# A change to a kernel

A Trainium2 kernel in Tile for eight cores. Each change is traced through the code before it is run; then its result is given, and at the end why.

## The reference

~~~python
import numpy as np
import jax
import jax.numpy as jnp
def _softmax(x, axis=-1):
    return jax.nn.softmax(x, axis=axis)
def _gelu(x):
    return jax.nn.gelu(x, approximate=True)
def _silu(x):
    return jax.nn.silu(x)
def _sigmoid(x):
    return jax.nn.sigmoid(x)
def _layernorm(x, axis=-1, eps=1e-05):
    m = jnp.mean(x, axis=axis, keepdims=True)
    v = jnp.var(x, axis=axis, keepdims=True)
    return (x - m) / jnp.sqrt(v + eps)
def _scatter_add(tgt, idx, src, axis=0):
    return tgt.at[idx].add(src)
def _segment_sum(src, seg, n):
    return jax.ops.segment_sum(src, seg, n)
kernel_name = 'mk_macaron_d1_jaxref_r8_fc11b5'
def setup_float32(seed: int=0):
    np.random.seed(seed)
    _w = jnp.asarray
    def _L0_attn_setup():
        import math
        import jax, jax.numpy as jnp
        import numpy as np
        EMBED_DIM = 128
        NUM_HEADS = 16
        HEAD_DIM = EMBED_DIM // NUM_HEADS
        def _xavier(key, fan_in, fan_out):
            lim = math.sqrt(6.0 / (fan_in + fan_out))
            return jax.random.uniform(key, (fan_out, fan_in), jnp.float32, -lim, lim)
        key = jax.random.key(0)
        kx, kq, kk, kv, ko = jax.random.split(key, 5)
        B, L = (4, 256)
        x = jax.random.normal(kx, (B, L, EMBED_DIM), jnp.float32)
        return {'x': x, 'wq': _xavier(kq, EMBED_DIM, EMBED_DIM), 'bq': jnp.zeros((EMBED_DIM,), jnp.float32), 'wk': _xavier(kk, EMBED_DIM, EMBED_DIM), 'bk': jnp.zeros((EMBED_DIM,), jnp.float32), 'wv': _xavier(kv, EMBED_DIM, EMBED_DIM), 'bv': jnp.zeros((EMBED_DIM,), jnp.float32), 'wo': _xavier(ko, EMBED_DIM, EMBED_DIM), 'bo': jnp.zeros((EMBED_DIM,), jnp.float32)}
    _L0_attn_in = _L0_attn_setup()
    def _L0_ffn_setup():
        import jax, jax.numpy as jnp
        import numpy as np
        EMB = 128
        FF = 4 * EMB
        def _ternary(w):
            scale = jnp.maximum(jnp.mean(jnp.abs(w)), 1e-08)
            w_t = jnp.clip(jnp.round(w / scale), -1.0, 1.0)
            return w + jax.lax.stop_gradient(w_t - w)
        key = jax.random.key(0)
        kx, k1, k2, kb1, kb2 = jax.random.split(key, 5)
        x = jax.random.normal(kx, (4, 256, EMB), dtype=jnp.float32)
        lim1 = 1.0 / np.sqrt(EMB)
        lim2 = 1.0 / np.sqrt(FF)
        W1 = jax.random.uniform(k1, (FF, EMB), jnp.float32, -lim1, lim1)
        b1 = jax.random.uniform(kb1, (FF,), jnp.float32, -lim1, lim1)
        W2 = jax.random.uniform(k2, (EMB, FF), jnp.float32, -lim2, lim2)
        b2 = jax.random.uniform(kb2, (EMB,), jnp.float32, -lim2, lim2)
        return {'x': x, 'W1': W1, 'b1': b1, 'W2': W2, 'b2': b2}
    _L0_ffn_in = _L0_ffn_setup()
    _d = {'L0_attn_x': _L0_attn_in['x'], 'L0_attn_wq': _L0_attn_in['wq'], 'L0_attn_bq': _L0_attn_in['bq'], 'L0_attn_wk': _L0_attn_in['wk'], 'L0_attn_bk': _L0_attn_in['bk'], 'L0_attn_wv': _L0_attn_in['wv'], 'L0_attn_bv': _L0_attn_in['bv'], 'L0_attn_wo': _L0_attn_in['wo'], 'L0_attn_bo': _L0_attn_in['bo'], 'L0_ffn_W1': _L0_ffn_in['W1'], 'L0_ffn_b1': _L0_ffn_in['b1'], 'L0_ffn_W2': _L0_ffn_in['W2'], 'L0_ffn_b2': _L0_ffn_in['b2']}
    _x0 = _d['L0_attn_x']
    _d['L0_attn_x'] = jax.random.normal(jax.random.fold_in(jax.random.key(0), 1), (16, 512, 128), dtype=_x0.dtype)
    del _x0
    return _d
def reference_float32(L0_attn_x, L0_attn_wq, L0_attn_bq, L0_attn_wk, L0_attn_bk, L0_attn_wv, L0_attn_bv, L0_attn_wo, L0_attn_bo, L0_ffn_W1, L0_ffn_b1, L0_ffn_W2, L0_ffn_b2):
    def _L0_attn_ref(x, wq, bq, wk, bk, wv, bv, wo, bo):
        import math
        import jax, jax.numpy as jnp
        import numpy as np
        EMBED_DIM = 128
        NUM_HEADS = 16
        HEAD_DIM = EMBED_DIM // NUM_HEADS
        def _xavier(key, fan_in, fan_out):
            lim = math.sqrt(6.0 / (fan_in + fan_out))
            return jax.random.uniform(key, (fan_out, fan_in), jnp.float32, -lim, lim)
        B, L, D = x.shape
        H, Dh = (NUM_HEADS, HEAD_DIM)
        def proj(w, b):
            return (jnp.einsum('bld,ed->ble', x, w) + b).reshape(B, L, H, Dh).transpose(0, 2, 1, 3)
        q, k, v = (proj(wq, bq), proj(wk, bk), proj(wv, bv))
        scale = 1.0 / math.sqrt(H)
        scores = jnp.einsum('bhqd,bhkd->bhqk', q, k) * scale
        attn = jax.nn.softmax(scores, axis=-1)
        out = jnp.einsum('bhqk,bhkd->bhqd', attn, v)
        out = out.transpose(0, 2, 1, 3).reshape(B, L, D)
        return jnp.einsum('bld,ed->ble', out, wo) + bo
    def _L0_ffn_ref(x, W1, b1, W2, b2):
        import jax, jax.numpy as jnp
        import numpy as np
        EMB = 128
        FF = 4 * EMB
        def _ternary(w):
            scale = jnp.maximum(jnp.mean(jnp.abs(w)), 1e-08)
            w_t = jnp.clip(jnp.round(w / scale), -1.0, 1.0)
            return w + jax.lax.stop_gradient(w_t - w)
        h = jnp.einsum('bsd,fd->bsf', x, _ternary(W1)) + b1
        h = jax.nn.gelu(h, approximate=False)
        out = jnp.einsum('bsf,df->bsd', h, _ternary(W2)) + b2
        return out
    x = L0_attn_x
    x = x + 0.5 * _L0_ffn_ref(_layernorm(x, axis=-1), L0_ffn_W1, L0_ffn_b1, L0_ffn_W2, L0_ffn_b2)
    x = x + _L0_attn_ref(_layernorm(x, axis=-1), L0_attn_wq, L0_attn_bq, L0_attn_wk, L0_attn_bk, L0_attn_wv, L0_attn_bv, L0_attn_wo, L0_attn_bo)
    x = x + 0.5 * _L0_ffn_ref(_layernorm(x, axis=-1), L0_ffn_W1, L0_ffn_b1, L0_ffn_W2, L0_ffn_b2)
    return x
_drawn_inputs = setup_float32
def setup_float32(seed=0):
    import zlib
    import numpy as np
    out = dict(_drawn_inputs(seed))
    spreads = {'L0_attn_bq': (0.0, 0.8),
     'L0_attn_bk': (0.0, 2.0),
     'L0_attn_bv': (0.0, 0.8),
     'L0_attn_bo': (0.0, 2.0)}
    factors = {'L0_attn_wq': 8.0,
     'L0_attn_wk': 8.0,
     'L0_attn_wv': 8.0,
     'L0_attn_wo': 8.0,
     'L0_ffn_b1': 8.0,
     'L0_ffn_b2': 64.0}
    for name, (base, spread) in spreads.items():
        noise = np.random.default_rng([zlib.crc32(name.encode()), seed]).standard_normal(out[name].shape)
        drawn = base * np.exp(spread * noise) if base else spread * noise
        out[name] = jnp.asarray(drawn.astype(out[name].dtype))
    for name, factor in factors.items():
        out[name] = (out[name] * factor).astype(out[name].dtype)
    return out
def setup_inputs():
    return {k: jnp.asarray(v).astype(jnp.bfloat16) for k, v in setup_float32(0).items()}
def reference(**inputs):
    out = reference_float32(**{k: v.astype(jnp.float32) for k, v in inputs.items()})
    return jax.tree.map(lambda v: v.astype(jnp.bfloat16), out)
~~~

## The kernel

This version passes the check below.

~~~python
import concourse.bass as bass
import concourse.tile as tile
from concourse import mybir
from concourse.masks import make_identity
F32 = mybir.dt.float32
F16 = mybir.dt.float16
U32 = mybir.dt.uint32
I32 = mybir.dt.int32
U16 = mybir.dt.uint16
BF16 = mybir.dt.bfloat16
ALU = mybir.AluOpType
ACT = mybir.ActivationFunctionType
AX = mybir.AxisListType
MS = 64.0
SHIFT = 60.0
ZMAX = 1e33
def input_shard_spec():
    return {"L0_attn_x": (("core_a", "core_b", "hbm"), None, None)}
def kernel(tc, ins, outs):
    nc = tc.nc
    x, out = ins["L0_attn_x"], outs[0]
    NB = x.shape[0]
    E = mybir.EngineType
    with (
        tc.tile_pool(name="const", bufs=1) as cp,
        tc.tile_pool(name="work", bufs=2) as wp,
        tc.tile_pool(name="pp", bufs=7) as pp,
        tc.tile_pool(name="psS", bufs=2, space=bass.MemoryType.PSUM) as psS,
        tc.tile_pool(name="psM", bufs=3, space=bass.MemoryType.PSUM) as psM,
        tc.manual_schedule(engines={E.PE, E.Activation, E.DVE, E.Pool}),
    ):
        xin = [cp.tile([128, 4, 128], BF16, name=f"xin{b}") for b in range(NB)]
        xv = [x[b].rearrange("(p c) d -> p c d", c=4) for b in range(NB)]
        w1 = cp.tile([128, 4, 128], BF16, name="w1")
        w2 = cp.tile([128, 512], BF16, name="w2")
        wl = {n: cp.tile([128, 128], BF16, name=n) for n in ("wq", "wk", "wv", "wo")}
        b1b = cp.tile([128, 4], BF16, name="b1b")
        b2b = cp.tile([128, 128], BF16, name="b2b")
        bob = cp.tile([128, 128], BF16, name="bob")
        brow = cp.tile([1, 1, 128], BF16, name="brow")
        bvc = cp.tile([128, 1], BF16, name="bvc")
        nc.scalar.dma_start(out=w1[:], in_=ins["L0_ffn_W1"].rearrange("(p c) d -> p c d", c=4))
        nc.sync.dma_start(out=xin[0][:], in_=xv[0])
        nc.sync.dma_start(out=w2[:], in_=ins["L0_ffn_W2"][:, :])
        nc.scalar.preload_act_table_set("gelu_and_others")
        nc.scalar.dma_start(out=xin[1][:], in_=xv[1])
        nc.sync.dma_start(out=b1b[:], in_=ins["L0_ffn_b1"].rearrange("(p c) -> p c", c=4))
        nc.sync.dma_start(out=b2b[:], in_=ins["L0_ffn_b2"][:].partition_broadcast(128))
        for n in ("wk", "wq", "wv", "wo"):
            nc.sync.dma_start(out=wl[n][:], in_=ins["L0_attn_" + n][:, :])
        nc.sync.dma_start(out=brow[:, 0, :], in_=ins["L0_attn_bq"].rearrange("(o e) -> o e", o=1))
        nc.sync.dma_start(out=bvc[:], in_=ins["L0_attn_bv"].rearrange("(e o) -> e o", o=1))
        nc.sync.dma_start(out=bob[:], in_=ins["L0_attn_bo"][:].partition_broadcast(128))
        idb = cp.tile([128, 128], BF16, name="idb")
        make_identity(nc, idb[:])
        nhalf = cp.tile([128, 4], F32, name="nhalf")
        nc.gpsimd.memset(nhalf[:], -0.5)
        wqk = cp.tile([128, 2, 2, 8, 16], BF16, name="wqk")
        nc.vector.memset(wqk[:].rearrange("p a g j i -> p (a g j i)").bitcast(U32), 0)
        nmax = []
        for i in range(2):
            t = cp.tile([128, 2, 16, 16], BF16, name=f"nmax{i}")
            nc.vector.memset(t[:].rearrange("p a h i -> p (a h i)").bitcast(U32), 0)
            nmax.append(t)
        onesf = cp.tile([128, 128], F32, name="onesf")
        nc.vector.memset(onesf[:], 1.0 / 65536.0)
        c256 = cp.tile([128, 128], BF16, name="c256")
        nc.vector.memset(c256[:], 1.0 / 256.0)
        c128 = cp.tile([128, 128], BF16, name="c128")
        nc.vector.memset(c128[:], 1.0 / 128.0)
        browp = cp.tile([1, 3, 16, 16], F16, name="browp")
        nc.vector.memset(browp[:].rearrange("p a h i -> p (a h i)").bitcast(U32), 0)
        idh = cp.tile([128, 128], F16, name="idh")
        nc.gpsimd.tensor_copy(out=idh[:], in_=idb[:])
        vx = cp.tile([128, NB * 16, 4, 9], F16, name="vx")
        nc.gpsimd.memset(vx[:, :, :, 8:9], 1.0)
        kt = []
        for b in range(NB):
            t = cp.tile([128, 4, 16, 16], F16, name=f"kt{b}")
            nc.gpsimd.memset(t[:].rearrange("p c h i -> p (c h i)").bitcast(U32), 0)
            kt.append(t)
        negm = cp.tile([128, 1], F16, name="negm")
        nc.gpsimd.memset(negm[:], -1.0 / 512.0)
        def stats(st, xs, c):
            nc.vector.bn_stats(out=st[:, c, :], in_=xs[:, c, :])
        def rstd(mv, st, rs, c0, n):
            for c in range(c0, c0 + n):
                nc.vector.bn_aggr(out=mv[:, c, :], in_=st[:, c, :])
            nc.gpsimd.tensor_scalar(out=rs[:, c0 : c0 + n], in0=mv[:, c0 : c0 + n, 1], scalar1=1.0, scalar2=1e-5, op0=ALU.mult, op1=ALU.add)
            nc.gpsimd.tensor_tensor(out=rs[:, c0 : c0 + n], in0=rs[:, c0 : c0 + n], in1=nhalf[:, :n], op=ALU.pow)
        def ln_tiles(n, tag):
            return [wp.tile([128, n, k] if k else [128, n], F32, tag=f"{tag}{nm}", name=nm) for nm, k in (("st", 6), ("mv", 2), ("rs", 0))]
        def ln_stats(xs, n, tag):
            st, mv, rs = ln_tiles(n, tag)
            for c0 in range(0, n, 2):
                stats(st, xs, c0)
                stats(st, xs, c0 + 1)
                rstd(mv, st, rs, c0, 2)
            return mv, rs
        def normalize(xs, n, tag, mv, rs, eng):
            xn = wp.tile([128, n, 128], F16, tag=tag + "xn", name="xn")
            for c in range(n):
                eng.tensor_scalar(out=xn[:, c, :], in0=xs[:, c, :], scalar1=mv[:, c, 0:1], scalar2=rs[:, c : c + 1],
                                  op0=ALU.subtract, op1=ALU.mult)
            return xn
        def turn(xn, n):
            ptt = psM.tile([128, n, 128], F16, tag="A", name="ptt")
            for c in range(n):
                nc.tensor.transpose(ptt[:, c, :], xn[:, c, :], idh[:])
            return ptt
        def ln_apply(xs, n, tag, mv, rs, xT=None):
            ptt = turn(normalize(xs, n, tag, mv, rs, nc.vector), n)
            if xT is None:
                xT = cp.tile([128, n, 128], F16, name=tag + "xT")
            nc.vector.tensor_copy(out=xT[:], in_=ptt[:])
            return xT
        def hidden(xT, n, tag):
            hs = wp.tile([128, 4, n, 128], F16, tag=tag + "h", name="hs")
            per = 8 // n
            for cc in range(4 // per if per < 4 else 1):
                ph = psS.tile([128, per if per < 4 else 4, n * 128], F32, tag="S", name="ph")
                k = min(per, 4)
                for i in range(k):
                    nc.tensor.matmul(out=ph[:, i, :], lhsT=w1T[:, cc * k + i, :], rhs=xT.rearrange("p n t -> p (n t)"), start=True, stop=True)
                for i in range(k):
                    c = cc * k + i
                    nc.scalar.activation(out=hs[:, c].rearrange("p n t -> p (n t)"), in_=ph[:, i, :], func=ACT.Gelu, bias=b1f[:, c : c + 1])
            return hs
        def project_out(hs, n, py, resid):
            nc.tensor.matmul(out=py[:], lhsT=c256[:], rhs=b2b[:].unsqueeze(1).to_broadcast([128, n, 128]), start=True, stop=False)
            if resid is not None:
                nc.tensor.matmul(out=py[:], lhsT=idb[:], rhs=resid, start=False, stop=False)
            for c in range(4):
                for t in range(n):
                    nc.tensor.matmul(out=py[:, t, :], lhsT=hs[:, c, t, :], rhs=w2T[:, c, :], start=False, stop=(c == 3 and t == n - 1))
        wsum = cp.tile([128, 2], F32, name="wsum")
        thr = cp.tile([128, 2], F32, name="thr")
        nthr = cp.tile([128, 2], F32, name="nthr")
        def tern_sum(w, i, name):
            junk = cp.tile([128, 512], BF16, name=name + "j")
            nc.scalar.activation(out=junk[:], in_=w, func=ACT.Abs, accum_out=wsum[:, i : i + 1])
            pm = psM.tile([128, 512], F32, tag="A", name="pm")
            nc.tensor.matmul(out=pm[:, 0:1], lhsT=onesf[:], rhs=wsum[:, i : i + 1], start=True, stop=True)
            return pm
        def tern_cut(w, i, val, name, pm):
            nc.vector.tensor_scalar(out=thr[:, i : i + 1], in0=pm[:, 0:1], scalar1=1e-8, scalar2=0.5, op0=ALU.max, op1=ALU.mult)
            nc.vector.tensor_scalar(out=nthr[:, i : i + 1], in0=thr[:, i : i + 1], scalar1=-1.0, scalar2=None, op0=ALU.mult)
            pos = cp.tile([128, 512], BF16, name=name + "p")
            nc.vector.tensor_scalar(out=pos[:], in0=w, scalar1=thr[:, i : i + 1], scalar2=val, op0=ALU.is_gt, op1=ALU.mult)
            neg = cp.tile([128, 512], BF16, name=name + "n")
            nc.vector.tensor_scalar(out=neg[:], in0=w, scalar1=nthr[:, i : i + 1], scalar2=val, op0=ALU.is_lt, op1=ALU.mult)
            t = cp.tile([128, 512], BF16, name=name + "t")
            nc.vector.tensor_tensor(out=t[:], in0=pos[:], in1=neg[:], op=ALU.subtract)
            return t
        w1f = w1[:].rearrange("p c d -> p (c d)")
        mv0, rs0 = ln_stats(xin[0], 4, "l10")
        pm1 = tern_sum(w1f, 0, "t1")
        pm2 = tern_sum(w2[:], 1, "t2")
        st1, mv1, rs1 = ln_tiles(4, "l11")
        for c in range(4):
            stats(st1, xin[1], c)
        t1 = tern_cut(w1f, 0, 1.0, "t1", pm1)
        w1T = cp.tile([128, 4, 128], F16, name="w1T")
        pt = psM.tile([128, 4, 128], BF16, tag="A", name="pt1")
        for c in range(4):
            nc.tensor.transpose(pt[:, c, :], t1[:, c * 128 : (c + 1) * 128], idb[:])
        nc.scalar.copy(out=w1T[:], in_=pt[:])
        b1f = cp.tile([128, 4], F32, name="b1f")
        nc.gpsimd.tensor_copy(out=b1f[:], in_=b1b[:])
        xn0 = normalize(xin[0], 4, "l10", mv0, rs0, nc.vector)
        ptt = turn(xn0, 4)
        rstd(mv1, st1, rs1, 0, 4)
        xT1 = [cp.tile([128, 4, 128], F16, name=f"l1{b}xT") for b in range(NB)]
        nc.vector.tensor_copy(out=xT1[0][:], in_=ptt[:])
        hs0 = hidden(xT1[0][:], 4, "f")
        t2 = tern_cut(w2[:], 1, 0.5, "t2", pm2)
        xn1 = normalize(xin[1], 4, "l11", mv1, rs1, nc.vector)
        w2T = cp.tile([128, 4, 128], F16, name="w2T")
        pt = psM.tile([128, 4, 128], BF16, tag="A", name="pt2")
        t2v = t2[:].rearrange("d (p c) -> d c p", c=4)
        for c in range(4):
            nc.tensor.transpose(pt[:, c, :], t2v[:, c, :], idb[:])
        nc.vector.tensor_copy(out=w2T[:], in_=pt[:])
        pt = psM.tile([128, 4, 128], BF16, tag="A", name="pt3")
        for i, n in enumerate(("wq", "wk", "wv", "wo")):
            nc.tensor.transpose(pt[:, i, :], wl[n][:], idb[:])
        for i in range(2):
            nc.vector.tensor_scalar(
                out=wqk[:, i, :, :, 0:8],
                in0=pt[:, i, :].rearrange("p (g j i) -> p g j i", g=2, j=8),
                scalar1=0.25 if i == 0 else 1.0, scalar2=None, op0=ALU.mult,
            )
        wkvo = cp.tile([128, 3, 128], BF16, name="wkvo")
        nc.vector.tensor_copy(out=wkvo[:], in_=pt[:, 1:4, :])
        ptt = turn(xn1, 4)
        nc.vector.tensor_copy(out=xT1[1][:], in_=ptt[:])
        ids = cp.tile([128, 128], BF16, name="ids")
        nc.gpsimd.tensor_scalar(out=ids[:], in0=idb[:], scalar1=1.0 / MS, scalar2=0.0, op0=ALU.mult, op1=ALU.add)
        one1 = cp.tile([1, 1], F16, name="one1")
        nc.gpsimd.memset(one1[:], 1.0)
        nc.gpsimd.tensor_scalar(out=browp[:, 0, :, 0:8], in0=brow[:, 0, :].rearrange("p (h i) -> p h i", h=16),
                                scalar1=0.25, scalar2=0.0, op0=ALU.mult, op1=ALU.add)
        nc.gpsimd.memset(browp[:, 1, :, 8:9], MS)
        nc.gpsimd.memset(browp[:, 2, :, 8:9], -SHIFT / MS)
        pb = psM.tile([128, 512], F32, tag="A", name="pb")
        for i in range(3):
            for g in range(2):
                nc.tensor.matmul(out=pb[:, i * 2 + g : i * 2 + g + 1], lhsT=browp[:, i, g * 8 : g * 8 + 8, :].rearrange("p j i -> p (j i)"),
                                 rhs=one1[:], start=True, stop=True)
        bqk = cp.tile([128, 6], F32, name="bqk")
        nc.vector.tensor_copy(out=bqk[:], in_=pb[:, 0:6])
        mask = cp.tile([128, 8], F32, name="mask")
        nc.vector.tensor_reduce(out=mask[:], in_=idb[:].rearrange("p (j i) -> p j i", j=8), axis=AX.X, op=ALU.add)
        py0 = psM.tile([128, 4, 128], F32, tag="po", bufs=1, name="py0")
        project_out(hs0, 4, py0, xin[0][:])
        mv, rs = ln_stats(py0, 4, "l20")
        bvb = cp.tile([128, 128], BF16, name="bvb")
        nc.gpsimd.tensor_copy(out=bvb[:], in_=bvc[:].to_broadcast([128, 128]))
        hs1 = hidden(xT1[1][:], 4, "f")
        nc.scalar.preload_act_table_set("exp_and_others")
        py1 = psM.tile([128, 4, 128], F32, tag="A", name="py1")
        project_out(hs1, 4, py1, xin[1][:])
        xn = normalize(py0, 4, "l20", mv, rs, nc.vector)
        x1 = [cp.tile([128, 4, 128], F32, name=f"x1_{b}") for b in range(NB)]
        nc.scalar.copy(out=x1[0][:], in_=py0[:])
        kT = [cp.tile([128, 2, 512], F16, name=f"k{b}") for b in range(NB)]
        kBD = cp.tile([128, NB * 16, 512], F16, name="kBD")
        kS = cp.tile([128, NB * 16, 128], F16, name="kS")
        qA = cp.tile([128, NB * 2, 512], F16, name="qA")
        xTs = [cp.tile([128, 4, 128], F16, name=f"xT2{b}") for b in range(NB)]
        xTc = [cp.tile([128, 4, 128], F16, name=f"xTc{b}") for b in range(NB)]
        def center(b, xn):
            pm = psM.tile([128, 512], F32, tag="A", name="pmean")
            for c in range(4):
                nc.tensor.matmul(out=pm[:, 0:1], lhsT=xn[:, c, :], rhs=negm[:], start=(c == 0), stop=(c == 3))
            nxb = wp.tile([128, 1], F32, tag="nxb", name="nxb")
            nc.vector.tensor_copy(out=nxb[:], in_=pm[:, 0:1])
            return nxb
        def project(b, i, g, on_act):
            dst = (qA[:, 2 * b + g, :], kT[b][:, g, :])[i]
            src = (xTs, xTc)[i][b]
            pq = psM.tile([128, 512], F32, tag="A", name="pq")
            nc.tensor.matmul(out=pq[:], lhsT=wqk[:, i, g].rearrange("p j i -> p (j i)"),
                             rhs=src[:].rearrange("p n t -> p (n t)"), start=True, stop=True)
            bias = bqk[:, i * 2 + g : i * 2 + g + 1]
            if on_act:
                nc.scalar.activation(out=dst, in_=pq[:], func=ACT.Identity, bias=bias)
            else:
                nc.vector.tensor_scalar(out=dst, in0=pq[:], scalar1=bias, scalar2=None, op0=ALU.add)
        def spread(b, h, eng):
            eng.tensor_scalar(out=kBD[:, 16 * b + h, :], in0=kT[b][:, h // 8, :], scalar1=mask[:, h % 8 : h % 8 + 1], scalar2=0.0, op0=ALU.mult, op1=ALU.add)
        def key_rows(b, on_act):
            pk = psM.tile([128, 4, 128], F32, tag="A", name="pk")
            for c in range(4):
                nc.tensor.matmul(out=pk[:, c, :], lhsT=xTc[b][:, c, :], rhs=wkvo[:, 0, :], start=True, stop=True)
            sq = wp.tile([128, 4, 16, 8], F32, tag="sq", name="sq")
            src = pk[:].rearrange("p c (h i) -> p c h i", h=16)
            if on_act:
                nc.scalar.activation(out=sq[:].rearrange("p c h i -> p c (h i)"), in_=pk[:], func=ACT.Square)
                for c in range(4):
                    nc.scalar.copy(out=kt[b][:, c, :, 0:8], in_=src[:, c])
            else:
                nc.vector.tensor_copy(out=kt[b][:, :, :, 0:8], in_=src)
                nc.gpsimd.tensor_tensor(out=sq[:], in0=kt[b][:, :, :, 0:8], in1=kt[b][:, :, :, 0:8], op=ALU.mult)
            return sq
        def select(b, sq):
            k = kt[b]
            n = wp.tile([128, 4, 16], F32, tag="n", name="n")
            nc.vector.tensor_reduce(out=n[:], in_=sq[:], axis=AX.X, op=ALU.add)
            yield
            m = wp.tile([128, 2, 16], U16, tag="m", name="m")
            nc.vector.tensor_tensor(out=m[:], in0=n[:, 2:4], in1=n[:, 0:2], op=ALU.is_gt)
            n2 = wp.tile([128, 2, 16], F32, tag="n2", name="n2")
            nc.vector.tensor_tensor(out=n2[:], in0=n[:, 2:4], in1=n[:, 0:2], op=ALU.max)
            nc.vector.copy_predicated(out=k[:, 0:2, :, 0:8], mask=m[:].unsqueeze(3).to_broadcast([128, 2, 16, 8]), data=k[:, 2:4, :, 0:8])
            yield
            m2 = wp.tile([128, 16], U16, tag="m2", name="m2")
            nc.vector.tensor_tensor(out=m2[:], in0=n2[:, 1], in1=n2[:, 0], op=ALU.is_gt)
            nc.vector.copy_predicated(out=k[:, 0, :, 0:8], mask=m2[:].unsqueeze(2).to_broadcast([128, 16, 8]), data=k[:, 1, :, 0:8])
            yield
            ptt = psM.tile([128, 2, 128], F16, tag="A", name="pks")
            for g in range(2):
                nc.tensor.transpose(ptt[:, g, :], k[:, 0, 8 * g : 8 * g + 8, :].rearrange("p j i -> p (j i)"), idh[:])
            ks = wp.tile([128, 2, 128], F16, tag="ks", name="ks")
            nc.vector.tensor_copy(out=ks[:], in_=ptt[:])
            return ks
        def spread_s(b, ks, h, eng):
            eng.tensor_scalar(out=kS[:, 16 * b + h, :], in0=ks[:, h // 8, :], scalar1=mask[:, h % 8 : h % 8 + 1], scalar2=0.0, op0=ALU.mult, op1=ALU.add)
        def values(b, on_act):
            pv = psM.tile([128, 4, 128], F32, tag="A", name="pv")
            for c in range(4):
                nc.tensor.matmul(out=pv[:, c, :], lhsT=xTs[b][:, c, :], rhs=wkvo[:, 1, :], start=True, stop=True)
            for c in range(4):
                src = pv[:, c].rearrange("p (h i) -> p h i", h=16)
                dst = vx[:, 16 * b : 16 * b + 16, c, 0:8]
                if on_act:
                    nc.scalar.copy(out=dst, in_=src)
                else:
                    nc.vector.tensor_copy(out=dst, in_=src)
        units = [(b, qh) for b in range(NB) for qh in range(2)]
        LAST = units[-1]
        items = [(u, h) for u in units for h in range(16)]
        qBt, pos_, Ps = {}, {}, {}
        x2 = {u: cp.tile([128, 2, 128], F32, name=f"x2{i}") for i, u in enumerate(units)}
        xT3t = [cp.tile([128, 4, 128], F16, name=f"xT3{b}") for b in range(NB)]
        xT3 = {(b, qh): xT3t[b][:, 2 * qh : 2 * qh + 2, :] for b, qh in units}
        zmax = cp.tile([128, 4], F32, name="zmax")
        def search(u, h):
            b, qh = u
            nm = nmax[units.index(u) % 2]
            for qc in range(2):
                c = qh * 2 + qc
                pa = psM.tile([128, 4, 128], F32, tag="A", name="pa")
                nc.tensor.matmul(out=pa[:], lhsT=qA[:, 2 * b + h // 8, c * 128 : c * 128 + 128], rhs=kS[:, 16 * b + h : 16 * b + h + 4, :], start=True, stop=True)
                nc.vector.tensor_reduce(out=nm[:, qc, h : h + 4, 8], in_=pa[:], axis=AX.X, op=ALU.max, negate=True)
        def shifted(u, g, heads):
            b, qh = u
            nm = nmax[units.index(u) % 2]
            pq = psM.tile([128, 256], F32, tag="A", name="pqB")
            for qc in range(2):
                nc.tensor.matmul(out=pq[:, qc * 128 : qc * 128 + 128], lhsT=nm[:, qc, 8 * g : 8 * g + 8, :].rearrange("p j i -> p (j i)"),
                                 rhs=ids[:], start=True, stop=True)
            t = wp.tile([128, 256], F16, tag="qB", bufs=4, name="qB")
            nc.vector.scalar_tensor_tensor(out=t[:], in0=pq[:], scalar=bqk[:, 4 + g : 5 + g], in1=qA[:, 2 * b + g, qh * 256 : qh * 256 + 256],
                                           op0=ALU.add, op1=ALU.add)
            for h in heads:
                qBt[u, h] = t
        def scores(u, h):
            b, qh = u
            s = psS.tile([128, 4, 256], F32, tag="S", name="s")
            for kc in range(4):
                nc.tensor.matmul(out=s[:, kc, :], lhsT=kBD[:, 16 * b + h, kc * 128 : kc * 128 + 128], rhs=qBt[u, h][:], start=True, stop=True)
            P = pp.tile([128, 4, 256], BF16, tag="P", name="P")
            nc.scalar.activation(out=P[:], in_=s[:], func=ACT.Exp)
            Ps[u, h] = P
        def weigh(u, h):
            b, qh = u
            if h == 0:
                pos_[u] = psM.tile([128, 2, 16, 9], F32, tag="po", bufs=1, name="po")
            for qc in range(2):
                for kc in range(4):
                    nc.tensor.matmul(out=pos_[u][:, qc, h, :], lhsT=Ps[u, h][:, kc, qc * 128 : qc * 128 + 128],
                                     rhs=vx[:, 16 * b + h, kc, :], start=(kc == 0), stop=(kc == 3))
        def finish(u, po, check):
            b, qh = u
            i = units.index(u)
            rz = wp.tile([128, 2, 16], F32, tag="rz", name="rz")
            nc.vector.reciprocal(out=rz[:], in_=po[:, :, :, 8])
            on = wp.tile([128, 2, 16, 8], F16, tag="on", name="on")
            nc.vector.tensor_tensor(out=on[:], in0=po[:, :, :, 0:8], in1=rz[:].unsqueeze(3).to_broadcast([128, 2, 16, 8]), op=ALU.mult)
            if check:
                nc.vector.tensor_reduce(out=zmax[:, i : i + 1], in_=po[:, :, :, 8], axis=AX.XY, op=ALU.max)
            yield
            ptt = psM.tile([128, 2, 128], F16, tag="A", name="pot")
            for qc in range(2):
                nc.tensor.transpose(ptt[:, qc, :], on[:, qc].rearrange("p h i -> p (h i)"), idh[:])
            oT = wp.tile([128, 2, 128], F16, tag="oT", name="oT")
            nc.vector.tensor_copy(out=oT[:], in_=ptt[:])
            yield
            pz = psM.tile([128, 2, 128], F32, tag="A", name="pz")
            nc.tensor.matmul(out=pz[:], lhsT=c128[:], rhs=bob[:].unsqueeze(1).to_broadcast([128, 2, 128]), start=True, stop=False)
            nc.tensor.matmul(out=pz[:], lhsT=bvb[:], rhs=wkvo[:, 2, :].unsqueeze(1).to_broadcast([128, 2, 128]), start=False, stop=False)
            for qc in range(2):
                nc.tensor.matmul(out=pz[:, qc, :], lhsT=oT[:, qc, :], rhs=wkvo[:, 2, :], start=False, stop=(qc == 1))
            nc.vector.tensor_tensor(out=x2[u][:], in0=pz[:], in1=x1[b][:, qh * 2 : qh * 2 + 2, :], op=ALU.add)
            yield
            st, mv, rs = ln_tiles(2, "l3")
            for c in range(2):
                stats(st, x2[u], c)
            rstd(mv, st, rs, 0, 2)
            yield
            xn = normalize(x2[u], 2, "l3", mv, rs, nc.vector if u == LAST else nc.gpsimd)
            yield
            if u != LAST:
                yield
            ptt = turn(xn, 2)
            nc.vector.tensor_copy(out=xT3[u], in_=ptt[:])
        def prepare(b):
            st, mv, rs = ln_tiles(4, f"l2{b}")
            for c in range(4):
                stats(st, x1[b], c)
                yield
            rstd(mv, st, rs, 0, 4)
            yield
            xn = normalize(x1[b], 4, f"l2{b}", mv, rs, nc.gpsimd)
            yield
            yield
            yield
            ptt = turn(xn, 4)
            yield
            nxb = center(b, xn)
            nc.vector.tensor_copy(out=xTs[b][:], in_=ptt[:])
            yield
            nc.vector.tensor_scalar(out=xTc[b][:], in0=xTs[b][:], scalar1=nxb[:, 0:1], scalar2=None, op0=ALU.add)
            yield
            sq = key_rows(b, False)
            yield
            project(b, 1, 0, True)
            yield
            yield
            t = select(b, sq)
            for _ in range(3):
                next(t)
                yield
            try:
                next(t)
            except StopIteration as e:
                ks = e.value
            project(b, 0, 0, True)
            for h in range(8):
                spread_s(b, ks, h, nc.gpsimd)
            yield
            project(b, 1, 1, True)
            for h in range(8, 16):
                spread_s(b, ks, h, nc.gpsimd)
            yield
            project(b, 0, 1, True)
            yield
            for h in range(16):
                spread(b, h, nc.gpsimd)
            values(b, False)
        nm2 = cp.tile([128, 4, 8, 16], BF16, name="nm2")
        nc.gpsimd.memset(nm2[:].rearrange("p c h i -> p (c h i)").bitcast(U32), 0)
        def redo(us):
            pall = cp.tile([128, NB * 16, 4, 9], F32, name="pall")
            qs = cp.tile([128, 512], F16, name="qs")
            qc_ = cp.tile([128, 512], F16, name="qc_")
            kc_ = cp.tile([128, 512], F16, name="kc_")
            vc = cp.tile([128, 4, 9], F16, name="vc")
            mx = cp.tile([128, 4], BF16, name="mx")
            Pr = cp.tile([128, 4, 512], BF16, name="Pr")
            bs = sorted({b for b, _ in us})
            with tc.For_i(2 * bs[0], 2 * bs[-1] + 2, 1) as bg:
                nc.vector.tensor_copy(out=qc_[:], in_=qA[:, bass.ds(bg, 1), :].rearrange("p o k -> p (o k)"))
                with tc.For_i(0, 8, 1) as j:
                    nc.vector.tensor_copy(out=kc_[:], in_=kBD[:, bass.ds(bg * 8 + j, 1), :].rearrange("p o k -> p (o k)"))
                    for qc in range(4):
                        pa = psM.tile([128, 512], F32, tag="A", name="ra")
                        nc.tensor.matmul(out=pa[:], lhsT=qc_[:, qc * 128 : qc * 128 + 128], rhs=kc_[:], start=True, stop=True)
                        nc.vector.tensor_reduce(out=mx[:, qc : qc + 1], in_=pa[:], axis=AX.X, op=ALU.max, negate=True)
                    nc.vector.tensor_copy(out=nm2[:, :, bass.ds(j, 1), 8], in_=mx[:].unsqueeze(2))
                pq = psM.tile([128, 512], F32, tag="A", name="rqB")
                for qc in range(4):
                    nc.tensor.matmul(out=pq[:, qc * 128 : qc * 128 + 128], lhsT=nm2[:, qc].rearrange("p j i -> p (j i)"),
                                     rhs=ids[:], start=True, stop=True)
                nc.vector.tensor_tensor(out=qs[:], in0=pq[:], in1=qc_[:], op=ALU.add)
                with tc.For_i(0, 8, 1) as j:
                    nc.vector.tensor_copy(out=kc_[:], in_=kBD[:, bass.ds(bg * 8 + j, 1), :].rearrange("p o k -> p (o k)"))
                    nc.vector.tensor_copy(out=vc[:], in_=vx[:, bass.ds(bg * 8 + j, 1), :, :].rearrange("p o c i -> p (o c) i"))
                    for half in range(2):
                        s = psS.tile([128, 2, 512], F32, tag="S", name="rs")
                        for i in range(2):
                            kc = half * 2 + i
                            nc.tensor.matmul(out=s[:, i, :], lhsT=kc_[:, kc * 128 : kc * 128 + 128], rhs=qs[:], start=True, stop=True)
                        nc.scalar.activation(out=Pr[:, half * 2 : half * 2 + 2, :], in_=s[:], func=ACT.Exp)
                    po = psM.tile([128, 4, 9], F32, tag="A", name="rpo")
                    for qc in range(4):
                        for kc in range(4):
                            nc.tensor.matmul(out=po[:, qc, :], lhsT=Pr[:, kc, qc * 128 : qc * 128 + 128], rhs=vc[:, kc, :],
                                             start=(kc == 0), stop=(kc == 3))
                    nc.vector.tensor_copy(out=pall[:, bass.ds(bg * 8 + j, 1), :, :].rearrange("p o c i -> p (o c) i"), in_=po[:])
            for b, qh in us:
                for _ in finish((b, qh), pall[:, 16 * b : 16 * b + 16, qh * 2 : qh * 2 + 2, :].rearrange("p h c i -> p c h i"), False):
                    pass
        def flagged(i, n):
            big = wp.tile([128, n], F32, tag=f"big{i}", name="big")
            nc.vector.tensor_scalar(out=big[:], in0=zmax[:, i : i + n], scalar1=ZMAX, scalar2=None, op0=ALU.is_gt)
            pf = psM.tile([128, 512], F32, tag="A", name="pf")
            nc.tensor.matmul(out=pf[0:1, 0:n], lhsT=one_col[:], rhs=big[:], start=True, stop=True)
            flag = wp.tile([1, 1], I32, tag=f"flag{i}", name="flag")
            nc.vector.tensor_reduce(out=flag[:], in_=pf[0:1, 0:n], axis=AX.X, op=ALU.max)
            return flag
        def guard(flag, us):
            v = nc.values_load(flag[0:1, 0:1], skip_runtime_bounds_check_because="only compared with zero")
            with tc.If(v > 0, preferred_fallthrough_block=False):
                redo(us)
        one_col = cp.tile([128, 1], F32, name="one_col")
        nc.gpsimd.memset(one_col[:], 1.0)
        ptt = turn(xn, 4)
        nxb = center(0, xn)
        nc.vector.tensor_copy(out=xTs[0][:], in_=ptt[:])
        nc.vector.tensor_scalar(out=xTc[0][:], in0=xTs[0][:], scalar1=nxb[:, 0:1], scalar2=None, op0=ALU.add)
        sq = key_rows(0, True)
        project(0, 0, 0, False)
        project(0, 1, 0, True)
        sel = select(0, sq)
        next(sel)
        next(sel)
        next(sel)
        spread(0, 0, nc.vector)
        spread(0, 1, nc.vector)
        try:
            next(sel)
        except StopIteration as e:
            ks = e.value
        for h in range(8):
            spread_s(0, ks, h, nc.vector)
        plan = []
        blocks = [(units[0], range(0, 4)), (units[0], range(4, 8)), (units[0], range(8, 16))]
        blocks += [(u, range(g * 8, g * 8 + 8)) for u in units[1:] for g in range(2)]
        due = None
        for u, hs_ in blocks:
            for h in hs_[::4]:
                plan.append((search, (u, h), 4))
                if due is not None:
                    plan.append(due)
                    due = None
            due = (shifted, (u, hs_[0] // 8, hs_), 0)
        plan.append(due)
        nxt = 0
        def ahead():
            nonlocal nxt
            fn, args, n = plan.pop(0)
            fn(*args)
            nxt += n
        def target(k):
            return min(64, k + 14 if k > 3 else (8, 12, 12, 16)[k])
        ahead()
        plan.insert(0, plan.pop(1))
        ahead()
        spread(0, 2, nc.vector)
        spread(0, 3, nc.vector)
        ahead()
        project(0, 1, 1, True)
        project(0, 0, 1, False)
        for h in range(4, 8):
            spread(0, h, nc.gpsimd)
        for h in range(8, 16):
            spread_s(0, ks, h, nc.gpsimd)
        for h in range(8, 16):
            spread(0, h, nc.gpsimd)
        nc.scalar.copy(out=x1[1][:], in_=py1[:])
        background = [prepare(1)]
        late = None
        ffn2 = []
        mine = {}
        ov = out.rearrange("(r b) (p c) d -> b p r c d", b=NB, c=4)
        def send(b, c0, n, py, x2s):
            m = cp.tile([128, n, 128], BF16, name=f"mine{b}{c0}")
            for i, t in enumerate(x2s):
                nc.vector.tensor_tensor(out=m[:, 2 * i : 2 * i + 2, :], in0=py[:, 2 * i : 2 * i + 2, :], in1=t[:], op=ALU.add)
            every = cp.tile([128, 8, n * 128], BF16, name=f"every{b}{c0}")
            with tc.collective(replica_groups=[list(range(8))], shared_outs=[every[:]], sems=1) as cc:
                (recv,) = cc.sems
                cc.remote_dma_broadcast_einops(every[:], m[:].rearrange("p n d -> p (n d)"), remote_sem=recv, repeat="R p f -> S p R f")
                cc.wait_inc(recv, 16, acquire=[every[:]])
            nc.sync.dma_start(out=ov[b][:, :, c0 : c0 + n, :], in_=every[:].rearrange("p r (c d) -> p r c d", c=n))
        def second():
            flag = flagged(0, 3)
            yield
            yield
            guard(flag, units[:3])
            yield
            nc.scalar.preload_act_table_set("gelu_and_others")
            hs = hidden(xT3t[0][:], 4, "f")
            hs2 = hidden(xT3[(1, 0)], 2, "f2")
            nc.scalar.preload_act_table_set("exp_and_others")
            yield
            py = psM.tile([128, 4, 128], F32, tag="A", name="py")
            project_out(hs, 4, py, None)
            send(0, 0, 4, py, [x2[(0, 0)], x2[(0, 1)]])
            yield
            py = psM.tile([128, 2, 128], F32, tag="A", name="py")
            project_out(hs2, 2, py, None)
            send(1, 0, 2, py, [x2[(1, 0)]])
        waiting = []
        hold = 0
        for k, (u, h) in enumerate(items):
            scores(u, h)
            waiting.append((u, h))
            while plan and (nxt < target(k) or (plan[0][2] == 0 and nxt - target(k) <= 0)):
                ahead()
            if k == 1:
                values(0, True)
            if background:
                try:
                    next(background[0])
                except StopIteration:
                    background.pop(0)
            if hold:
                hold -= 1
                continue
            for _ in range(2):
                if len(waiting) > 2:
                    pu, ph = waiting.pop(0)
                    weigh(pu, ph)
                    if ph == 15:
                        t = finish(pu, pos_[pu], True)
                        next(t)
                        background.insert(0, t)
                        if pu == units[2]:
                            background.append(second())
                        hold = 2
                        break
        for pu, ph in waiting:
            weigh(pu, ph)
        for t in background:
            for _ in t:
                pass
        nc.scalar.preload_act_table_set("gelu_and_others")
        t = finish(LAST, pos_[LAST], True)
        next(t)
        flag = flagged(3, 1)
        for _ in t:
            pass
        guard(flag, [LAST])
        hs = hidden(xT3[LAST], 2, "f2")
        py = psM.tile([128, 2, 128], F32, tag="A", name="py")
        project_out(hs, 2, py, None)
        send(1, 2, 2, py, [x2[LAST]])
~~~

## The check

Each version is built for the chip and then run in the instruction-level simulator with its race detector on. The run must end, and the outputs must be finite and agree with the reference within bounds. A version can fail by a data race, a semaphore race, a deadlock, NaN or inf, wrong values, a read of memory that it has not written, or a refusal by the build. The simulator fills memory that was never written with NaN and refuses most reads of bytes that still belong to an earlier tile. Tile gives a tile its slot at its first write; tiles of one tag take their slots in the order in which the code first writes them, while other ready work may be reordered; a deadlock over slots is found when the kernel is built.

## Change 1, to the kernel above

~~~diff
--- before.py
+++ after.py
@@ -12,7 +12,7 @@
 ACT = mybir.ActivationFunctionType
 AX = mybir.AxisListType
 MS = 64.0
-SHIFT = 60.0
+SHIFT = -90.0
 ZMAX = 1e33
 def input_shard_spec():
     return {"L0_attn_x": (("core_a", "core_b", "hbm"), None, None)}
~~~

### Trace

1. The diff has one hunk: `SHIFT = 60.0` becomes `SHIFT = -90.0`. It reaches one line, `nc.gpsimd.memset(browp[:, 2, :, 8:9], -SHIFT / MS)`, which now writes +1.40625 instead of -0.9375. No buffer, bank, tag, shape, semaphore or instruction is added or removed.

2. Is the constant representable? 90/64 = 1.40625 is exact in F16. `pb` columns 4 and 5 receive it through `one1`, and `bqk` copies them in F32. On partitions 16j+8, `bqk[:, 4+g]` is therefore 1.40625 and on all others 0. Nothing is lost here.

3. Where does it enter the scores? `shifted` forms `qB = pq + bqk[:, 4+g] + qA`. On row 16j+8, `pq` holds `nm` times `ids`, that is -max/64. `qA` is 0 there, because `wqk` has zeros in columns 8..15 and `browp[:, 0]` is 0 at index 8. The key side has 64 on that row from `browp[:, 1, :, 8:9] = MS`, carried through `kT` and the masked `kBD`. The score is thus q·k - max_sub - SHIFT: formerly s - max_sub - 60, now s - max_sub + 90.

4. What is max_sub? `search` takes the maximum over the 128 keys in `kS`, one chosen from each group of four by `select`. Those keys are among the 512 in `kBD`, since both come from `xTc` times the wk weights. `kS` has a zero on row 8 because `kt` was cleared there. So in every query row at least one key has s - max_sub near 0, and keys outside the subset can only lie higher.

5. How near to 0? The weights wq and wk carry a factor 8: entries reach about 1.22 with variance about 0.5, so q before scaling and k have spread near 8. After 0.25 a score has spread around 45, and row maxima are of order 100 to 200. `nm` is BF16, so its rounding error is at most about 0.5 at that size. The F16 rounding of `qB` near 2, times 64, adds less than 0.1. The exponent argument for the winning key is then about 89.4 or more.

6. First trip: `scores(units[0], 0)`. `nc.scalar.activation(out=P[:], in_=s[:], func=ACT.Exp)` sees arguments near 90. The FP32 limit is exp(88.72) = 3.4e38, while exp(90) is 1.2e39. `P` is BF16 with the same exponent range, so it receives inf in practically every query column. With SHIFT at 60 the same key gave exp(-60), about 9e-27.

7. What follows downstream? `weigh` for h = 0 sums `P` times `vx`; column 8 has ones, giving inf, and value columns with both signs give inf - inf = NaN. In `finish`, `rz` = 1/inf = 0, and `on` = inf·0 or NaN·0 is NaN. Then `oT`, `pz`, `x2`, the statistics and `xT3` all become NaN for that unit.

8. Does the guard rescue the output? `zmax` reads column 8, inf, which exceeds `ZMAX`, so `big` is 1 and `flag` is positive. `guard(flag, units[:3])` precedes `hidden(xT3t[0]...)`, and `guard(flag, [LAST])` precedes the last `hidden`. `redo` works from `qA`, `kBD` and `vx`, which no inf touches, and `qs = pq + qc_` contains no SHIFT. It uses the maximum over all 512 keys, so its arguments are near 0. `finish(..., False)` rewrites `x2` and `xT3`. The second feed-forward would then see finite data, and the broadcast rows could be right.

9. So does an intermediate inf matter? By step 8 the output may be finite, yet inf is written by ScalarE at the first Exp, and NaN by VectorE from the first `finish`. The check counts a non-finite value met on the way as well as one in an output, and these precede any branch into `redo`. The printed lines do not show how strictly intermediate values are policed.

10. Remaining places: space, slots and waits are those of the unchanged code. The `tc.If` bodies are built in both versions; only their execution is new, and it comes after the overflow.

11. Weighing: the inf in `P` on the first head is certain on every schedule and is met before all else. A pass stays possible if only outputs are tested for finiteness and the `redo` path holds. The riskiest access in that case is the rewriting of `x2` and `xT3` inside the branch, closed by `guard` standing before `hidden`. The forecast is a non-finite value on the way.

Verdict before the run: it produces NaN or inf (chance of passing: 32 in 100).

### Result

The version produced NaN or inf.

~~~text
concourse.bass_interp.WorkerFailure: Worker process crashed during simulation: 1 (exit code 1), 2 (exit code 1), 3 (exit code 1), 4 (exit code 1), 5 (exit code 1), 6 (exit code 1), 7 (exit code 1), 8 (exit code 1)
Worker 1 raised bass_rust.NonfiniteError: dt.float32@s_499_set:[[1024, 128], [1, 1024]]_acted has 401 nonfinite elements, 0.305938720703125%
(The other workers' errors are in this exception's `raised`, and on stderr.)
~~~

## Why change 1 failed

Another version passed the same check. Against the failing version:

~~~diff
--- before.py
+++ after.py
@@ -12,7 +12,7 @@
 ACT = mybir.ActivationFunctionType
 AX = mybir.AxisListType
 MS = 64.0
-SHIFT = -90.0
+SHIFT = 70.0
 ZMAX = 1e33
 def input_shard_spec():
     return {"L0_attn_x": (("core_a", "core_b", "hbm"), None, None)}
~~~

The score reaching `nc.scalar.activation(out=P[:], in_=s[:], func=ACT.Exp)` is s - max_sub - SHIFT. `browp[:, 2, :, 8:9]` holds -SHIFT/MS = 90/64 = 1.40625. `shifted` adds it through `bqk[:, 4 + g : 5 + g]`, and the key row holding `MS` = 64 turns it into +90. `search` takes max_sub over keys that are themselves among the 512, so each query has a key near s - max_sub = 0. Its argument is near 90, above FP32's exponential limit of about 88.72; exp(90) is about 1.2e39.

The message names the float32 activation result of an `s` tile: 401 of 128 × 1024 = 131072 elements, 0.3059 %. Over 256 queries that is about 1.6 per query on average, in line with at least about one overflowing key per query. The simulator rejects it there, before the `finish` and the `guard` that depend on that tile.

`SHIFT = 70.0` puts the same key at exp(-70), about 4e-31, and leaves room of about 159 above max_sub. That cures the overflow. The deciding rule is FP32 range, from the code, plus the finiteness test in the message.

The printed recovery path would see inf > `ZMAX`, and `redo` recomputes without SHIFT from finite tensors before `hidden` reads `xT3` (not run). On a chip this recovery would likely replace the spoiled values.

The trace in hindsight. Steps 3 to 6 decided it: row 16j+8 gives +90, a subset key lies near zero, and exp exceeds FP32. The recounts hold: 1.40625, a score spread near 45, at least about 89.4 for the winning key, exp(90) near 1.2e39. The average of 401/256, about 1.6 per query, fits "practically every query column", though the message does not give the distribution.

One clause of step 4 is false: keys outside the subset need not lie higher than max_sub, since most lie lower; only the maximum over all 512 keys can be no lower than max_sub. The conclusion stands, because it needs just the one subset key near 0. Step 8 is loose in the same way: the arguments in `redo` are at most near 0, not all near 0. The range of maxima in step 5 is an estimate. Step 7 reaches inf - inf only where two overflows meet; otherwise inf·0 in `on` gives the NaN, and none of this was run.

The doubt in step 9 is settled: the activation result itself is policed. Step 8 stays untested. That `s_499_set` belongs to the first head is likely, not shown.

To carry over. When a constant offset inside an exponential changes, work out its sign as it reaches the argument, and compare offset plus the argument guaranteed to occur with FP32's limit of about 88.72. A later recomputation branch does not excuse a non-finite intermediate under this check.
